# A change to a kernel

A Trainium2 kernel in Tile for eight cores. Each change is traced through the code before it is run; then its result is given, and at the end why.

## The inputs

From the reference program:

~~~python
kernel_name = 'mk_seq_postln_d1_jaxref_r4_b7ea01'
~~~

The reference program's inputs, by name, type and shape, before any split over the cores:

~~~text
L0_attn_x: bfloat16 [8, 1024, 256]
L0_attn_W_qkv: bfloat16 [16, 256, 48]
L0_attn_W_out: bfloat16 [16, 16, 256]
L0_ffn_mix_kernel: bfloat16 [3, 256]
L0_ffn_W1: bfloat16 [9, 256, 64]
L0_ffn_b1: bfloat16 [9, 64]
L0_ffn_W2: bfloat16 [9, 64, 256]
L0_ffn_b2: bfloat16 [9, 256]
L0_ffn_Wo1: bfloat16 [256, 64]
L0_ffn_bo1: bfloat16 [64]
L0_ffn_Wo2: bfloat16 [64, 9]
L0_ffn_bo2: bfloat16 [9]
L0_ffn_gamma: bfloat16 [256]
L0_ffn_beta: bfloat16 [256]
~~~

## The kernel

This version passes the check below.

~~~python
from contextlib import ExitStack
from concourse import mybir
F = mybir.dt.float32
BF = mybir.dt.bfloat16
FR = mybir.dt.float32r
I32 = mybir.dt.int32
AF = mybir.ActivationFunctionType
ALU = mybir.AluOpType
AX = mybir.AxisListType
ET = mybir.EngineType
S, D, NH, H, NP, DM = 1024, 256, 16, 16, 9, 64
CHUNKS = [(0, 25, [0, 1, 2]), (25, 24, [3, 4, 5]), (49, 15, [6, 7])]
LNBLK = [100, 128, 120]
EPS = 1e-5
NEG = -1e30
SAFE = 240.0
def input_shard_spec():
    return {"L0_attn_x": (("core_a", "core_b", "hbm"), None, None)}
def units_of_head():
    return [(kb, q) for kb in range(8) for q in range(2 * kb, 16)]
def runs_of(units):
    runs = []
    for i, (kb, q) in enumerate(units):
        if runs and runs[-1][1] == kb:
            runs[-1][3] += 1
        else:
            runs.append([i, kb, q, 1])
    return runs
def kernel(tc, ins, outs):
    nc = tc.nc
    with (
        tc.sbuf_pool(name="const", bufs=1) as cp,
        tc.sbuf_pool(name="work", bufs=2) as wp,
        tc.sbuf_pool(name="work4", bufs=4) as wq,
        tc.sbuf_pool(name="prob", bufs=5) as pp,
        ExitStack() as main,
    ):
        body(tc, nc, ins, outs[0], cp, wp, wq, pp, main)
def body(tc, nc, ins, out, cp, wp, wq, pp, main):
    x = ins["L0_attn_x"]
    mm = nc.tensor.matmul
    dve, pool, act = nc.vector, nc.gpsimd, nc.scalar
    ps = {}
    def misc(shape, dt=F):
        return ps["m"].tile(shape, dt, name="misc", tag="misc")
    x_sb = cp.tile([128, 8, D], BF, name="x_sb")
    xr = x[0].rearrange("(t p) d -> p t d", p=128)
    wraw = cp.tile([128, 2, 16, 48], BF, name="wraw")
    Wq = ins["L0_attn_W_qkv"]
    for i in range(2):
        nc.sync.dma_start(out=x_sb[:, 4 * i:4 * i + 4, :], in_=xr[:, 4 * i:4 * i + 4, :])
    for n0, n1 in ((0, 2), (2, 8)):
        for v in range(2):
            for dc in range(2):
                a, e = 8 * v + n0, 8 * v + n1
                nc.sync.dma_start(out=wraw[:, dc, a:e], in_=Wq[a:e, dc * 128:(dc + 1) * 128, :].rearrange("n p c -> p n c"))
    ld = nc.sync.dma_start
    w1b = cp.tile([128, 2, NP, DM], BF, name="w1b")
    wo1b = cp.tile([128, 2, DM], BF, name="wo1b")
    for v in range(2):
        ld(out=w1b[:, v], in_=ins["L0_ffn_W1"][:, v * 128:(v + 1) * 128, :].rearrange("n p m -> p n m"))
    ld(out=wo1b[:], in_=ins["L0_ffn_Wo1"].rearrange("(v p) m -> p v m", p=128))
    wo_sb = cp.tile([128, 2, D], BF, name="wo_sb")
    ld(out=wo_sb[:], in_=ins["L0_attn_W_out"].rearrange("n h d -> (n h) d").rearrange("(c p) d -> p c d", p=128))
    mkT = cp.tile([128, 2, 3], BF, name="mkT")
    for v in range(2):
        ld(out=mkT[:, v, :], in_=ins["L0_ffn_mix_kernel"][:, v * 128:(v + 1) * 128].rearrange("t p -> p t"))
    w2 = cp.tile([128, 5, D], BF, name="w2")
    w2f = ins["L0_ffn_W2"].rearrange("n m d -> (n m) d")
    ld(out=w2[:, 0:4, :], in_=w2f[0:512, :].rearrange("(i p) d -> p i d", p=128))
    ld(out=w2[0:64, 4, :], in_=w2f[512:576, :])
    ld(out=w2[64:73, 4, :], in_=ins["L0_ffn_b2"][:, :])
    b1b = cp.tile([128, 5], BF, name="b1b")
    b1f = ins["L0_ffn_b1"][:, :].flatten()
    ld(out=b1b[:, 0:4], in_=b1f[0:512].rearrange("(i p) -> p i", p=128))
    ld(out=b1b[0:64, 4:5], in_=b1f[512:576].unsqueeze(1))
    bo1b = cp.tile([64, 1], BF, name="bo1b")
    ld(out=bo1b[:], in_=ins["L0_ffn_bo1"][:].unsqueeze(1))
    wo2b = cp.tile([64, NP], BF, name="wo2b")
    ld(out=wo2b[:], in_=ins["L0_ffn_Wo2"][:, :])
    bo2b = cp.tile([1, NP], BF, name="bo2b")
    ld(out=bo2b[:], in_=ins["L0_ffn_bo2"][:].unsqueeze(0))
    gam = cp.tile([128, D], BF, name="gam")
    ld(out=gam[:], in_=ins["L0_ffn_gamma"][:].partition_broadcast(128))
    bet = cp.tile([1, D], BF, name="bet")
    ld(out=bet[:], in_=ins["L0_ffn_beta"][:].unsqueeze(0))
    warm = cp.tile([128, 512], BF, name="warm")
    dve.memset(warm[:], 0.0)
    idf = cp.tile([128, 128], F, name="idf")
    pool.memset(idf[:], 1.0)
    pool.affine_select(idf[:], idf[:], pattern=[[-1, 128]], compare_op=ALU.is_equal, fill=0.0, base=0, channel_multiplier=1)
    idb = cp.tile([128, 128], BF, name="idb")
    pool.memset(idb[:], 1.0)
    pool.affine_select(idb[:], idb[:], pattern=[[-1, 128]], compare_op=ALU.is_equal, fill=0.0, base=0, channel_multiplier=1)
    tiny = cp.tile([1, 2], F, name="tiny")
    act.activation(tiny[:], warm[0:1, 0:2], AF.Exp)
    head = tc.psum_pool(name="ps_head", bufs=6, reuse_waits="tile")
    ps["m"] = head.__enter__()
    warmp = tc.psum_pool(name="ps_warm", bufs=1, reuse_waits="tile")
    warmp_pool = warmp.__enter__()
    pw0 = warmp_pool.tile([128, 512], F, name="warmps")
    def keep_warm(n):
        for _ in range(n):
            mm(pw0[:], lhsT=warm[:, 0:128], rhs=warm[:], start=True, stop=True)
    keep_warm(4)
    idf4 = idf.rearrange("p (j c) -> p j c", c=32)
    mq = cp.tile([128, 1], F, name="mq")
    dve.tensor_reduce(mq[:], idf4[:, :, 0:16], axis=AX.XY, op=ALU.add)
    kone = cp.tile([128, 1], F, name="kone")
    dve.tensor_reduce(kone[:], idf4[:, :, 16:18], axis=AX.XY, op=ALU.add)
    blk = cp.tile([128, 4], BF, name="blk")
    with nc.allow_low_precision("sums of zeros and one 1"):
        dve.tensor_reduce(blk[:], idf4[:, :, :], axis=AX.X, op=ALU.add)
    negm = cp.tile([128, 128], BF, name="negm")
    pool.memset(negm[:], 0.0)
    pool.affine_select(negm[:], negm[:], pattern=[[-1, 128]], compare_op=ALU.is_ge, fill=NEG, base=0, channel_multiplier=1)
    e64 = cp.tile([128, 2, 32], BF, name="e64")
    with nc.allow_low_precision("sums of zeros and one 1"):
        dve.tensor_tensor(e64.rearrange("p h c -> p (h c)"), idb[:, 0:64], idb[:, 64:128], op=ALU.add)
    vs = cp.tile([128, 8, 16, 32], BF, name="vs")
    pool.memset(vs[:, :, :, 16:32].bitcast(F), 0.0)
    pool.memset(vs[:, :, :, 16:17], 1.0)
    sel = cp.tile([128, 2, 17], BF, name="sel")
    pool.memset(sel[:], 0.0)
    for j in range(4):
        pool.tensor_copy(sel[32 * j:32 * j + 17, j % 2, :], idb[32 * j:32 * j + 17, 32 * j:32 * j + 17])
    mdc = [cp.tile([128, 128], BF, name=f"mdc{i}") for i in range(len(CHUNKS))]
    def mask_step(ci):
        q0, w, _ = CHUNKS[ci]
        gx = wp.tile([128, 2, 2, 32], BF, name="gx", tag="gx")
        dve.memset(gx[:], 0.0)
        for h in range(2):
            dve.tensor_copy(gx[:, :, h, 0:w], idb[:, 64 * h + q0:64 * h + q0 + w].unsqueeze(1).to_broadcast([128, 2, w]))
        pm = misc([128, 128])
        mm(pm[:], lhsT=gx.rearrange("p u h c -> p (u h c)"), rhs=negm[:], start=True, stop=True)
        dve.tensor_copy(mdc[ci][:], pm[:])
    xT = cp.tile([128, 2, S], BF, name="xT")
    for hf in range(2):
        for v in range(2):
            pt = misc([128, 512], BF)
            for t in range(4):
                nc.tensor.transpose(pt[:, t * 128:(t + 1) * 128], x_sb[:, 4 * hf + t, v * 128:(v + 1) * 128], idb[:])
            (dve.tensor_copy, act.copy)[v](xT[:, v, hf * 512:(hf + 1) * 512], pt[:])
        keep_warm(2)
    wqk = cp.tile([128, 2, 4, 2, 4, 32], BF, name="wqk")
    def prep_w(eng, g):
        for c in range(2):
            for u in range(2):
                eng.tensor_copy(
                    wqk[:, :, g, c, 2 * u:2 * u + 2, :],
                    wraw.rearrange("p d (v g u) c -> p d g u v c", v=2, u=2)[:, :, g, u, :, 16 * c:16 * c + 32],
                )
    prep_w(dve, 0)
    qT = [cp.tile([128, S], BF, name=f"qT{g}") for g in range(4)]
    kT = [cp.tile([128, S], BF, name=f"kT{g}") for g in range(4)]
    qz = [[cp.tile([128, S], BF, name=f"qz{g}_{v}") for v in range(2)] for g in range(4)]
    mv2 = cp.tile([128, 2], F, name="mv2")
    for v in range(2):
        dve.tensor_reduce(mv2[:, v:v + 1], idf.rearrange("p (u v c) -> p v u c", v=2, c=32)[:, v], axis=AX.XY, op=ALU.add)
    def split_q(eng, g, h):
        for v in range(2):
            eng.tensor_scalar(qz[g][v][:, h], qT[g][:, h], mv2[:, v:v + 1], None, op0=ALU.mult)
    sq = [cp.tile([128, 2, S], BF, name=f"sq{i}") for i in range(2)]
    def proj(g, c, hf, p):
        for v in range(2):
            mm(p, lhsT=wqk[:, v, g, c].rearrange("p j c -> p (j c)"), rhs=xT[:, v, hf * 512:(hf + 1) * 512], start=(v == 0), stop=(v == 1))
    def evac_qk(g, c, hf, p):
        o = (qT, kT)[c][g][:, hf * 512:(hf + 1) * 512]
        if c == 0:
            act.activation(o, p, AF.Identity, scale=mq[:, 0:1])
        else:
            dve.tensor_scalar(o, p, mq[:, 0:1], kone[:, 0:1], op0=ALU.mult, op1=ALU.add)
    def norms(nrm, i0, i1, g):
        for i in range(i0, i1):
            mm(nrm[:, i, :], lhsT=sq[g % 2][:, i // 8, (i % 8) * 128:(i % 8 + 1) * 128], rhs=blk[:], start=True, stop=True)
    def square(g, hf):
        h = slice(hf * 512, (hf + 1) * 512)
        dve.tensor_tensor(sq[g % 2][:, 0, h], qT[g][:, h], qT[g][:, h], op=ALU.mult)
        dve.tensor_tensor(sq[g % 2][:, 1, h], kT[g][:, h], kT[g][:, h], op=ALU.mult)
    m1 = cp.tile([128, 4], F, name="m1")
    flags = [cp.tile([1, 1], I32, name=f"flag{i}") for i in range(2)]
    def set_max(g, nrm):
        dve.tensor_reduce(m1[:, g:g + 1], nrm.rearrange("p i j -> p (i j)"), axis=AX.X, op=ALU.max)
    def set_flag(i):
        pf = misc([2, 128])
        mm(pf[:], lhsT=m1[:, 2 * i:2 * i + 2], rhs=idf[:], start=True, stop=True)
        pf2 = wp.tile([2, 1], F, name="pf2", tag="pf2")
        dve.tensor_reduce(pf2[:], pf[:], axis=AX.X, op=ALU.max)
        pg = misc([1, 2])
        mm(pg[:], lhsT=pf2[:], rhs=idf[0:2, 0:2], start=True, stop=True)
        m2 = wp.tile([1, 1], F, name="m2", tag="m2")
        dve.tensor_reduce(m2[:], pg[:], axis=AX.X, op=ALU.max)
        dve.tensor_scalar(flags[i][:], m2[:], SAFE, None, op0=ALU.is_gt)
    def guard(i):
        rv = nc.values_load(flags[i][0:1, 0:1], engines={ET.PE, ET.DVE}, min_val=0, max_val=1,
                            skip_runtime_bounds_check_because="the result of a comparison, compared with 1 and not used as an address")
        with tc.If(rv == 1):
            for g in (2 * i, 2 * i + 1):
                mx = wp.tile([128, 8, 4], F, name="gmx", tag="gmx")
                mt = wp.tile([128, 1], F, name="gmt", tag="gmt")
                for j in range(4):
                    for qb in range(8):
                        n = 128 * qb + 128
                        for c in range(0, n, 512):
                            e = min(n, c + 512)
                            ps = misc([128, 512])
                            mm(ps[:, 0:e - c], lhsT=qT[g][32 * j:32 * j + 16, qb * 128:(qb + 1) * 128], rhs=kT[g][32 * j:32 * j + 16, c:e],
                               start=True, stop=True, tile_position=(32 * j, 0))
                            if e == n:
                                dve.tensor_tensor(ps[:, n - 128 - c:n - c], ps[:, n - 128 - c:n - c], negm[:], op=ALU.add)
                            dve.tensor_reduce(mx[:, qb, j:j + 1] if c == 0 else mt[:], ps[:, 0:e - c], axis=AX.X, op=ALU.max)
                            if c:
                                dve.tensor_tensor(mx[:, qb, j:j + 1], mx[:, qb, j:j + 1], mt[:], op=ALU.max)
                rr = wp.tile([128, 8, 4, 32], BF, name="grr", tag="grr")
                dve.memset(rr[:], 0.0)
                dve.tensor_scalar(rr[:, :, :, 16], mx[:], -1.0, None, op0=ALU.mult)
                dve.scalar_tensor_tensor(rr[:, :, :, 17], mx[:], -1.0, rr[:, :, :, 16], op0=ALU.mult, op1=ALU.subtract)
                for qb in range(8):
                    pt = misc([128, 128], BF)
                    nc.tensor.transpose(pt[:], rr[:, qb].rearrange("p j c -> p (j c)"), idb[:])
                    dve.tensor_tensor(qT[g][:, qb * 128:(qb + 1) * 128], qT[g][:, qb * 128:(qb + 1) * 128], pt[:], op=ALU.add)
                split_q(dve, g, slice(0, S))
    def proj_v(tt):
        p = misc([128, 2, 256])
        vps.append(p)
        for i in range(2):
            t = 2 * tt + i
            for v in range(2):
                mm(p[:, i, :], lhsT=xT[:, v, t * 128:(t + 1) * 128], rhs=wraw[:, v, :, 32:48], start=(v == 0), stop=(v == 1))
    def evac_v(t):
        (act.copy, dve.tensor_copy)[t // 2 % 2](
            vs[:, t, :, 0:16].rearrange("p (g u v) h -> p v (g u) h", u=2, v=2),
            vps[t // 2][:, t % 2].rearrange("p (v a h) -> p v a h", v=2, h=16),
        )
    vps = []
    prep_w(dve, 1)
    prep_w(pool, 2)
    prep_w(pool, 3)
    for g in range(2):
        for hf in range(2):
            h = slice(hf * 512, (hf + 1) * 512)
            for c in range(2):
                p = misc([128, 512])
                proj(g, c, hf, p[:])
                act.activation((qT, kT)[c][g][:, h], p[:], AF.Identity, scale=mq[:, 0:1], **(dict(bias=kone[:, 0:1]) if c else {}))
            square(g, hf)
            split_q(dve, g, h)
    nrm = warmp_pool.tile([128, 2, 16, 4], F, name="nrm")
    proj_v(0)
    norms(nrm[:, 0], 0, 16, 0)
    mask_step(0)
    proj_v(1)
    keep_warm(3)
    norms(nrm[:, 1], 0, 16, 1)
    dve.tensor_reduce(m1[:, 0:2], nrm.rearrange("p g i j -> p g (i j)"), axis=AX.X, op=ALU.max)
    proj_v(2)
    keep_warm(2)
    set_flag(0)
    for t in (0, 1, 2, 3):
        evac_v(t)
    proj_v(3)
    for t in (4, 5, 6, 7):
        evac_v(t)
    keep_warm(4)
    warmp.__exit__(None, None, None)
    head.__exit__(None, None, None)
    for k, nb in (("s", 2), ("b", 1), ("m", 3)):
        ps[k] = main.enter_context(tc.psum_pool(name=f"ps_{k}", bufs=nb, reuse_waits="tile"))
    guard(0)
    w1 = cp.tile([128, 2, NP * DM], FR, name="w1")
    pool.tensor_copy(w1[:], w1b.rearrange("p v n m -> p v (n m)"))
    wo1 = cp.tile([128, 2, DM], FR, name="wo1")
    pool.tensor_copy(wo1[:], wo1b[:])
    idr = cp.tile([128, 128], FR, name="idr")
    pool.tensor_copy(idr[:], idf[:])
    dg = cp.tile([128, 2, 3, 128], FR, name="dg")
    mkf = cp.tile([128, 2, 3], F, name="mkf")
    pool.tensor_copy(mkf[:], mkT[:])
    for v in range(2):
        for t in range(3):
            pool.tensor_scalar(dg[:, v, t, :], idf[:], mkf[:, v, t:t + 1], None, op0=ALU.mult)
    onesb = cp.tile([128, 2], BF, name="onesb")
    pool.memset(onesb[:], 1.0)
    oner = cp.tile([1, 128], BF, name="oner")
    pool.memset(oner[:], 1.0)
    onesf = cp.tile([1, 128], F, name="onesf")
    pool.memset(onesf[:], 1.0)
    half = cp.tile([128, 4], F, name="half")
    pool.memset(half[:], -0.5)
    cmean = cp.tile([128, 2], F, name="cmean")
    pool.memset(cmean[:], 1.0 / D)
    cmr = cp.tile([128, 2], FR, name="cmr")
    pool.tensor_copy(cmr[:], cmean[:])
    rank = cp.tile([128, 1, NP], F, name="rank")
    for i in range(NP):
        pool.memset(rank[:, 0, i:i + 1], float(NP - i))
    bo1 = cp.tile([64, 1], F, name="bo1")
    pool.tensor_copy(bo1[:], bo1b[:])
    wo2 = cp.tile([64, NP], F, name="wo2")
    pool.tensor_copy(wo2[:], wo2b[:])
    bo2 = cp.tile([1, NP], F, name="bo2")
    pool.tensor_copy(bo2[:], bo2b[:])
    x1 = cp.tile([128, 2, S + 2], FR, name="x1")
    zero2 = cp.tile([128, 2, 1], F, name="zero2")
    pool.memset(zero2[:], 0.0)
    pool.tensor_copy(x1[:, :, 0:1], zero2[:])
    pool.tensor_copy(x1[:, :, S + 1:S + 2], zero2[:])
    wmax = max(c[1] for c in CHUNKS)
    b2s = []
    for i in range(2):
        b2 = cp.tile([128, 4, wmax, 2, 16], BF, name=f"b2_{i}")
        pool.memset(b2.rearrange("p g q u a -> p (g q u a)").bitcast(F), 0.0)
        b2s.append(b2)
    hms = []
    for i in range(3):
        hm = cp.tile([128, 640], BF, name=f"hm{i}")
        pool.memset(hm[:, 576:640], 0.0)
        hms.append(hm)
    wsum = cp.tile([128, 2], F, name="wsum")
    b1f32 = cp.tile([128, 5], F, name="b1f32")
    pool.memset(b1f32[:], 0.0)
    pool.tensor_copy(b1f32[:, 0:4], b1b[:, 0:4])
    pool.tensor_copy(b1f32[0:64, 4:5], b1b[0:64, 4:5])
    b1s = cp.tile([128, 5, 16], BF, name="b1s")
    pool.memset(b1s[:], 0.0)
    for i in range(5):
        for k in range(2 if i < 4 else 1):
            pool.tensor_copy(b1s[64 * k:64 * k + 64, i, 2 * i + k:2 * i + k + 1], b1f32[64 * k:64 * k + 64, i:i + 1])
    UN = units_of_head()
    stream = []
    for ci, (q0, w, _) in enumerate(CHUNKS):
        cap = 512 // w // 2 * 2
        nt = -(-len(UN) // cap)
        U = -(-len(UN) // nt)
        U += U % 2
        tl = [UN[i:i + U] for i in range(0, len(UN), U)]
        for g in range(4):
            for i, units in enumerate(tl):
                for v in range(2):
                    stream.append(dict(ci=ci, g=g, v=v, units=units, runs=runs_of(units), first=(i == 0), last=(i == len(tl) - 1)))
    def emit_s(i):
        t = stream[i]
        q0, w, _ = CHUNKS[t["ci"]]
        g, v = t["g"], t["v"]
        s = ps["s"].tile([128, 2, 512], F, name="s", tag="s")
        first = True
        for pos, kb, qh, cnt in t["runs"]:
            for u in range(2):
                rows = slice(64 * u, 64 * u + 64)
                if qh == 2 * kb:
                    assert cnt >= 2
                    mm(
                        s[:, u, pos * w:(pos + 2) * w].rearrange("p (h c) -> p h c", c=w),
                        lhsT=mdc[t["ci"]][rows, :], rhs=e64[rows, :, 0:w],
                        start=first, stop=False, tile_position=(64 * u, 0), skip_group_check=True,
                    )
            for u in range(2):
                rows = slice(64 * u, 64 * u + 64)
                mm(
                    s[:, u, pos * w:(pos + cnt) * w],
                    lhsT=kT[g][rows, kb * 128:(kb + 1) * 128],
                    rhs=qz[g][v][rows, :].rearrange("p (a b) -> p a b", b=64)[:, qh:qh + cnt, q0:q0 + w],
                    start=(first and qh != 2 * kb), stop=True, tile_position=(64 * u, 0), skip_group_check=True,
                )
            first = False
        t["s"] = s
    def emit_e(i):
        t = stream[i]
        n = len(t["units"]) * CHUNKS[t["ci"]][1]
        p = pp.tile([128, 2, 512], BF, name="p", tag="p")
        act.activation(p[:, :, 0:n], t["s"][:, :, 0:n], AF.Exp, scale=0.25)
        t["p"] = p
    cur = {}
    def emit_av(i):
        a, b_ = stream[i], stream[i + 1]
        ci, g = a["ci"], a["g"]
        q0, w, _ = CHUNKS[ci]
        if a["first"]:
            cur["b"] = ps["b"].tile([128, 512], F, name="b", tag="b")
        b = cur["b"]
        runs = a["runs"]
        mms = [(vs, kb, qh, pos, cnt) for pos, kb, qh, cnt in runs]
        for r, (vt, kb, qh, pos, cnt) in enumerate(mms):
            for t in (a, b_):
                for u in range(2):
                    j = 2 * u + t["v"]
                    mm(
                        b[32 * j:32 * j + 32, qh * w:(qh + cnt) * w],
                        lhsT=vt[:, kb, 4 * g + j, :],
                        rhs=t["p"][:, u, pos * w:(pos + cnt) * w],
                        start=(a["first"] and r == 0), stop=(a["last"] and r == len(mms) - 1),
                        tile_position=(0, 32 * j), skip_group_check=True,
                    )
        cur["open"] = (b, 16 * w) if not a["last"] else None
        if a["last"]:
            b2 = b2s[ci % 2]
            view = b[:, 0:16 * w].rearrange("p (a b) -> p b a", b=w)
            if ci == len(CHUNKS) - 1:
                dve.tensor_copy(b2[0:64, g, 0:w, 0, :], view[0:64])
                dve.tensor_copy(b2[64:128, g, 0:w, 1, :], view[64:128])
            else:
                bb = wp.tile([128, wmax, 16], BF, name="bb", tag="bb")
                dve.tensor_copy(bb[:, 0:w, :], view)
                for u in range(2):
                    pool.tensor_copy(b2[64 * u:64 * u + 64, g, 0:w, u, :], bb[64 * u:64 * u + 64, 0:w, :])
    def post_steps(ci):
        q0, w, _ = CHUNKS[ci]
        n = 16 * w
        tok0 = 16 * q0
        b2 = b2s[ci % 2]
        L = LNBLK[ci]
        T = n // L
        st = {}
        def c_step(a, e):
            if a == 0:
                st["y"] = wp.tile([128, 2, n], FR, name="y", tag="y")
                st["yt"] = wp.tile([128, 2, n], F, name="yt", tag="yt")
            c = misc([128, e - a, 2, 17])
            for q in range(a, e):
                for g in range(4):
                    mm(c[32 * g:32 * g + 32, q - a], lhsT=b2[:, g, q].rearrange("p u a -> p (u a)"), rhs=sel[:], start=True, stop=True, tile_position=(0, 32 * g))
            r = wp.tile([128, 13, 2], F, name="r", tag="r")
            dve.reciprocal(r[:, 0:e - a, :], c[:, :, :, 16])
            dve.tensor_tensor(r[:, 0:e - a, :], r[:, 0:e - a, :], wsum[:].unsqueeze(1).to_broadcast([128, e - a, 2]), op=ALU.mult)
            dve.tensor_tensor(
                st["yt"][:, :, a * 16:e * 16].rearrange("p v (q h) -> p q v h", h=16),
                c[:, :, :, 0:16], r[:, 0:e - a, :].unsqueeze(3).to_broadcast([128, e - a, 2, 16]), op=ALU.mult)
        def y_step():
            y, yt = st["y"], st["yt"]
            ysq = wp.tile([128, 2, n], FR, name="ysq", tag="ysq")
            dve.tensor_tensor(y[:], yt[:], xT[:, :, tok0:tok0 + n], op=ALU.add)
            if over:
                act.activation(ysq[:], y[:], AF.Square)
            else:
                pool.tensor_tensor(ysq[:, 0], y[:, 0], y[:, 0], op=ALU.mult)
                dve.tensor_tensor(ysq[:, 1], y[:, 1], y[:, 1], op=ALU.mult)
            st["ysq"] = ysq
        def stat_step():
            ps = misc([128, T, 2, 2])
            for i in range(T):
                for k, src in enumerate((st["y"], st["ysq"])):
                    for v in range(2):
                        mm(ps[0:L, i, k, :], lhsT=src[:, v, i * L:(i + 1) * L], rhs=cmr[:], start=(v == 0), stop=(v == 1))
            mean = wp.tile([128, T], F, name="mean", tag="mean")
            dve.tensor_copy(mean[0:L], ps[0:L, :, 0, 0])
            var = wp.tile([128, T], F, name="var", tag="var")
            dve.tensor_tensor(var[0:L], mean[0:L], mean[0:L], op=ALU.mult)
            dve.scalar_tensor_tensor(var[0:L], ps[0:L, :, 1, 0], EPS, var[0:L], op0=ALU.add, op1=ALU.subtract)
            rr = wp.tile([128, 2, T], FR, name="rr", tag="rr")
            rs = wp.tile([128, T], F, name="rs", tag="rs")
            pool.tensor_tensor(rs[0:L], var[0:L], half[0:L, 0:T], op=ALU.pow)
            st["mean"], st["rs"], st["rr"] = mean, rs, rr
        def rr_step():
            rr, rs = st["rr"], st["rs"]
            dve.tensor_copy(rr[0:L, 0, :], rs[0:L])
            dve.scalar_tensor_tensor(rr[0:L, 1, :], st["mean"][0:L], -1.0, rs[0:L], op0=ALU.mult, op1=ALU.mult)
        def bc_step(k):
            bc = misc([128, n])
            for i in range(T):
                mm(bc[:, i * L:(i + 1) * L], lhsT=st["rr"][0:L, k, i:i + 1].to_broadcast([L, 128]), rhs=idr[0:L, 0:L], start=True, stop=True)
            if k == 0:
                dve.tensor_tensor(st["yt"][:], st["y"][:], bc[:].unsqueeze(1).to_broadcast([128, 2, n]), op=ALU.mult)
            else:
                dve.tensor_tensor(x1[:, :, 1 + tok0:1 + tok0 + n], st["yt"][:], bc[:].unsqueeze(1).to_broadcast([128, 2, n]), op=ALU.add)
        m = -(-w // (-(-w // 13)))
        steps = [(1, lambda a=a: c_step(a, min(a + m, w))) for a in range(0, w, m)]
        steps[0] = (0.75 + 0.007 * n, steps[0][1])
        return steps + [(0.8, y_step), (1.3 + 0.006 * n, stat_step), (2.4, rr_step), (0.4, lambda: bc_step(0)), (0.6, lambda: bc_step(1))]
    def ffn_steps(ci):
        tl = CHUNKS[ci][2]
        T = len(tl)
        W = 128 * T
        s0 = 128 * tl[0]
        st = {}
        def conv_step(v):
            if v == 0:
                st["xm"] = wp.tile([128, 2, W], FR, name="xm", tag="xm")
            xm = st["xm"]
            pc = misc([128, W])
            for t in range(3):
                mm(pc[:], lhsT=dg[:, v, t, :], rhs=x1[:, v, s0 + t:s0 + t + W], start=(t == 0), stop=(t == 2))
            (act.copy if over and v else dve.tensor_copy)(xm[:, v, :], pc[:])
        def o_step():
            po = misc([64, W])
            for v in range(2):
                mm(po[:], lhsT=wo1[:, v], rhs=st["xm"][:, v, :], start=(v == 0), stop=(v == 1))
            th = wp.tile([64, W], F, name="th", tag="th")
            act.activation(th[:], po[:], AF.Tanh, bias=bo1[:, 0:1])
            st["th"] = th
        def score_step():
            sc = misc([128, T, NP])
            for t in range(T):
                mm(sc[:, t, :], lhsT=st["th"][:, t * 128:(t + 1) * 128], rhs=wo2[:], start=True, stop=False)
                mm(sc[:, t, :], lhsT=onesf[:], rhs=bo2[:], start=False, stop=True)
            mx = wp.tile([128, T], F, name="mx", tag="mx")
            dve.tensor_reduce(mx[:], sc[:], axis=AX.X, op=ALU.max)
            eq = wp.tile([128, T, NP], F, name="eq", tag="eq")
            dve.tensor_tensor(eq[:], sc[:], mx[:].unsqueeze(2).to_broadcast([128, T, NP]), op=ALU.is_equal)
            dve.tensor_tensor(eq[:], eq[:], rank[:].to_broadcast([128, T, NP]), op=ALU.mult)
            dve.tensor_reduce(mx[:], eq[:], axis=AX.X, op=ALU.max)
            oh = wp.tile([128, T, NP], BF, name="oh", tag="oh")
            dve.tensor_tensor(oh[:], eq[:], mx[:].unsqueeze(2).to_broadcast([128, T, NP]), op=ALU.is_equal)
            st["oh"] = oh
            st["ob16"] = wp.tile([128, T, D], BF, name="ob16", tag="ob16")
        def h_step(t):
            oh = st["oh"]
            hm = hms[tl[t] % 3]
            pa = misc([128, 8, DM])
            for v in range(2):
                mm(pa.rearrange("p n m -> p (n m)"), lhsT=st["xm"][:, v, t * 128:(t + 1) * 128], rhs=w1[:, v, 0:512], start=(v == 0), stop=(v == 1))
            pool.tensor_copy(hm[:, 576:585], oh[:, t, :])
            dve.tensor_tensor(hm[:, 0:512].rearrange("p (n m) -> p n m", m=DM), pa[:], oh[:, t, 0:8].unsqueeze(2).to_broadcast([128, 8, DM]), op=ALU.mult)
            pb = misc([128, DM])
            for v in range(2):
                mm(pb[:], lhsT=st["xm"][:, v, t * 128:(t + 1) * 128], rhs=w1[:, v, 512:576], start=(v == 0), stop=(v == 1))
            dve.tensor_tensor(hm[:, 512:576], pb[:], oh[:, t, 8:9].to_broadcast([128, DM]), op=ALU.mult)
        def ht_step(t):
            hm = hms[tl[t] % 3]
            pt = misc([128, 5, 128], BF)
            for i in range(5):
                nc.tensor.transpose(pt[:, i, :], hm[:, i * 128:(i + 1) * 128], idb[:])
            ht = wq.tile([128, 5, 128], BF, name="ht", tag="ht")
            (act.copy if over else dve.tensor_copy)(ht[:], pt[:])
            st["ht", t] = ht
        def xt_step(t):
            px = misc([128, D])
            mm(px[:], lhsT=oner[:], rhs=bet[:], start=True, stop=False, skip_group_check=True)
            for v in range(2):
                mm(px[:, v * 128:(v + 1) * 128], lhsT=x1[:, v, 1 + s0 + t * 128:1 + s0 + (t + 1) * 128], rhs=idr[:], start=False, stop=(v == 1), skip_group_check=True)
            xtb = wq.tile([128, D], F, name="xtb", tag="xtb")
            (act.copy if over else dve.tensor_copy)(xtb[:], px[:])
            st["xtb", t] = xtb
        def z_step(t):
            z = misc([128, D])
            ht = st["ht", t]
            for v in range(2):
                mm(z[:, v * 128:(v + 1) * 128], lhsT=x1[:, v, 1 + s0 + t * 128:1 + s0 + (t + 1) * 128], rhs=idr[:], start=(v == 0), stop=False, skip_group_check=True)
            for i in range(5):
                kk = 128 if i < 4 else 73
                mm(z[:], lhsT=ht[0:kk, i, :], rhs=w2[0:kk, i, :], start=False, stop=(i == 4), skip_group_check=True)
            f = wq.tile([128, D], F, name="f", tag="f")
            bs = wq.tile([128, 6], F, name="bs", tag="bs")
            mv = wq.tile([128, 2], F, name="mv", tag="mv")
            rs = wq.tile([128, 1], F, name="rs2", tag="rs2")
            dve.bn_stats(bs[:], z[:])
            dve.bn_aggr(mv[:], bs[:])
            dve.tensor_scalar(rs[:], mv[:, 1:2], EPS, None, op0=ALU.add)
            pool.tensor_tensor(rs[:], rs[:], half[:, 0:1], op=ALU.pow)
            dve.scalar_tensor_tensor(f[:], z[:], mv[:, 0:1], gam[:], op0=ALU.subtract, op1=ALU.mult)
            st["f", t], st["rs2", t] = f, rs
        def f_step(t):
            f = st["f", t]
            dve.scalar_tensor_tensor(f[:], f[:], st["rs2", t][:, 0:1], st["xtb", t][:], op0=ALU.mult, op1=ALU.add)
            bs = wq.tile([128, 6], F, name="bs3", tag="bs3")
            mv = wq.tile([128, 2], F, name="mv3", tag="mv3")
            rs = wq.tile([128, 1], F, name="rs3", tag="rs3")
            dve.bn_stats(bs[:], f[:])
            dve.bn_aggr(mv[:], bs[:])
            dve.tensor_scalar(rs[:], mv[:, 1:2], EPS, None, op0=ALU.add)
            pool.tensor_tensor(rs[:], rs[:], half[:, 0:1], op=ALU.pow)
            st["mv3", t], st["rs3", t] = mv, rs
        def o16_step(t):
            dve.tensor_scalar(st["ob16"][:, t, :], st["f", t][:], st["mv3", t][:, 0:1], st["rs3", t][:, 0:1], op0=ALU.subtract, op1=ALU.mult)
        def send_step():
            ob16 = st["ob16"]
            ev = cp.tile([128, 8, T, D], BF, name=f"every{ci}")
            with tc.collective(replica_groups=[list(range(8))], shared_outs=[ev[:]], sems=1) as cc:
                (recv,) = cc.sems
                inc = cc.remote_dma_broadcast_einops(ev[:], ob16[:], remote_sem=recv, repeat="R p t f -> S p R t f")
                cc.wait_inc(recv, inc, acquire=[ev[:]])
            for t in range(T):
                nc.sync.dma_start(
                    out=out[:, s0 + 128 * t:s0 + 128 * (t + 1), :].rearrange("r p d -> p r d"),
                    in_=ev[:, :, t, :],
                )
        left = [T]
        def done():
            left[0] -= 1
            if not left[0]:
                send_step()
        def spawn():
            score_step()
            for t in range(T):
                chains.append([now + 1.8 + 1.5 * t, [(0, lambda t=t: h_step(t)), (0.5, lambda t=t: xt_step(t)), (1.1, lambda t=t: ht_step(t)), (1.2, lambda t=t: z_step(t)),
                                                 (2.2, lambda t=t: f_step(t)), (2.2, lambda t=t: o16_step(t)), (0, done)]])
        steps = [(1.8, lambda: conv_step(0)), (0.7, lambda: conv_step(1)), (1.2, o_step)]
        return steps + [(1.8, spawn)]
    def wsum_step():
        pw = misc([128, 4])
        for v in range(2):
            for c in range(2):
                mm(pw[:, 2 * v:2 * v + 2], lhsT=wo_sb[:, c, v * 128:(v + 1) * 128], rhs=onesb[:], start=(c == 0), stop=(c == 1))
        dve.tensor_copy(wsum[:], pw.rearrange("p (v t) -> p v t", t=2)[:, :, 0])
    def b2_step():
        pb = misc([128, D])
        for i in range(5):
            kk = 128 if i < 4 else 64
            mm(pb[64:73, :], lhsT=b1s[0:kk, i, 0:9], rhs=w2[0:kk, i, :], start=(i == 0), stop=(i == 4), tile_position=(0, 64))
        dve.tensor_tensor(w2[64:73, 4, :], pb[64:73, :], w2[64:73, 4, :], op=ALU.add)
    N = len(stream)
    chains = []
    over = False
    def proj_chain(g):
        st = {}
        def pj(hf, c):
            p = misc([128, 512])
            proj(g, c, hf, p[:])
            dve.tensor_scalar(((qT, kT)[c])[g][:, hf * 512:(hf + 1) * 512], p[:], mq[:, 0:1], kone[:, 0:1] if c else None, op0=ALU.mult, **(dict(op1=ALU.add) if c else {}))
            if c:
                square(g, hf)
            else:
                split_q(dve, g, slice(hf * 512, (hf + 1) * 512))
        def nr(a):
            if a == 0:
                st["n"] = misc([128, 16, 4])
            norms(st["n"], a, a + 8, g)
            if a:
                set_max(g, st["n"])
        return [(0.8, lambda hf=hf, c=c: pj(hf, c)) for hf in range(2) for c in range(2)] + [(1.6, lambda: nr(0)), (0, lambda: nr(8))]
    def dummy(n):
        pd = misc([128, 512])
        for _ in range(n):
            mm(pd[:], lhsT=warm[:, 0:128], rhs=warm[:], start=True, stop=True)
    def fillers(most):
        k = 0
        for ch in list(chains):
            while ch[1] and ch[0] <= now and k < most:
                f = ch[1].pop(0)[1]
                f()
                k += 1
                if ch[1]:
                    ch[0] = now + ch[1][0][0]
            if not ch[1]:
                chains.remove(ch)
        return k
    g2 = next(i for i in range(N) if stream[i]["g"] == 2)
    chains.append([0, proj_chain(2) + proj_chain(3) + [(1.0, lambda: set_flag(1))]])
    chains.append([14.0, [(0, wsum_step), (1.5, b2_step)] + [(1.5, lambda ci=ci: mask_step(ci)) for ci in range(1, len(CHUNKS))]])
    now = 0.0
    emit_s(0)
    emit_s(1)
    dummy(4)
    for t in range(N):
        now += 0.06 + 1.667e-3 * len(stream[t]["units"]) * CHUNKS[stream[t]["ci"]][1]
        emit_e(t)
        if t + 2 < N:
            if t + 2 == g2:
                guard(1)
                dummy(2)
            emit_s(t + 2)
        if t % 2 == 1:
            emit_av(t - 1)
            if stream[t]["last"] and stream[t]["g"] == 3:
                ci = stream[t]["ci"]
                steps = post_steps(ci) + ffn_steps(ci)
                chains.append([now + steps[0][0], steps])
        if not fillers(2) and t % 2 == 1:
            dummy(1)
    over = True
    while chains:
        now += 0.5
        fillers(99)
~~~

## The check

Each version is built for the chip and then run in the instruction-level simulator with its race detector on. The run must end, and the outputs must be finite and agree with the reference within bounds. A version can fail by a data race, a semaphore race, a deadlock, NaN or inf, wrong values, a read of memory that it has not written, or a refusal by the build. The simulator fills memory that was never written with NaN and refuses most reads of bytes that still belong to an earlier tile. Tile gives a tile its slot at its first write; tiles of one tag take their slots in the order in which the code first writes them, while other ready work may be reordered; a deadlock over slots is found when the kernel is built.

## Change 1, to the kernel above

~~~diff
--- before.py
+++ after.py
@@ -476,6 +476,14 @@
             if v == 0:
                 st["xm"] = wp.tile([128, 2, W], FR, name="xm", tag="xm")
             xm = st["xm"]
+            if not over:
+                ca = wp.tile([128, W], F, name="ca", tag="ca")
+                cb = wp.tile([128, W], F, name="cb", tag="cb")
+                pool.tensor_scalar(ca[:], x1[:, v, s0:s0 + W], mkf[:, v, 0:1], None, op0=ALU.mult)
+                for t in (1, 2):
+                    pool.tensor_scalar(cb[:], x1[:, v, s0 + t:s0 + t + W], mkf[:, v, t:t + 1], None, op0=ALU.mult)
+                    pool.tensor_tensor(xm[:, v, :] if t == 2 else ca[:], ca[:], cb[:], op=ALU.add)
+                return
             pc = misc([128, W])
             for t in range(3):
                 mm(pc[:], lhsT=dg[:, v, t, :], rhs=x1[:, v, s0 + t:s0 + t + W], start=(t == 0), stop=(t == 2))
@@ -583,7 +591,7 @@
             for t in range(T):
                 chains.append([now + 1.8 + 1.5 * t, [(0, lambda t=t: h_step(t)), (0.5, lambda t=t: xt_step(t)), (1.1, lambda t=t: ht_step(t)), (1.2, lambda t=t: z_step(t)),
                                                  (2.2, lambda t=t: f_step(t)), (2.2, lambda t=t: o16_step(t)), (0, done)]])
-        steps = [(1.8, lambda: conv_step(0)), (0.7, lambda: conv_step(1)), (1.2, o_step)]
+        steps = [(1.8, lambda: conv_step(0)), (0.7, lambda: conv_step(1)), (1.2 if over else 6.5, o_step)]
         return steps + [(1.8, spawn)]
     def wsum_step():
         pw = misc([128, 4])
@@ -634,7 +642,8 @@
                 chains.remove(ch)
         return k
     g2 = next(i for i in range(N) if stream[i]["g"] == 2)
-    chains.append([0, proj_chain(2) + proj_chain(3) + [(1.0, lambda: set_flag(1))]])
+    proj_g2 = proj_chain(2) + proj_chain(3) + [(1.0, lambda: set_flag(1))]
+    chains.append([0, proj_g2])
     chains.append([14.0, [(0, wsum_step), (1.5, b2_step)] + [(1.5, lambda ci=ci: mask_step(ci)) for ci in range(1, len(CHUNKS))]])
     now = 0.0
     emit_s(0)
@@ -645,6 +654,9 @@
         emit_e(t)
         if t + 2 < N:
             if t + 2 == g2:
+                for _, f in proj_g2:
+                    f()
+                proj_g2.clear()
                 guard(1)
                 dummy(2)
             emit_s(t + 2)
@@ -654,7 +666,7 @@
                 ci = stream[t]["ci"]
                 steps = post_steps(ci) + ffn_steps(ci)
                 chains.append([now + steps[0][0], steps])
-        if not fillers(2) and t % 2 == 1:
+        if (t < g2 or t % 2 == 1) and not fillers(2 if t < g2 else 4) and t % 2 == 1:
             dummy(1)
     over = True
     while chains:
~~~

### Trace

1. The diff, in order.
 - `conv_step`: when `over` is false, three taps run on GpSimd through new tags `ca` and `cb` (pool `work`, 2 slots each, [128, W] fp32) into `xm`, with no `misc` PSUM tile.
 - `steps` of `ffn_steps`: the delay before `o_step` becomes 6.5 unless `over`.
 - `proj_g2` names the list of the projection chain and is put in `chains`.
 - At `t + 2 == g2`, what is left in that list is called and then cleared, before `guard(1)`.
 - From `t = g2` on, `fillers` runs on odd t only, with up to 4 steps.

2. Arithmetic of the new convolution. `pool.tensor_scalar(ca[:], x1[:, v, s0:s0 + W], mkf[:, v, 0:1], ...)` is tap 0. At t=1, cb = tap 1 and ca = ca + cb. At t=2, cb = tap 2 and `xm[:, v, :]` receives ca + cb. The old path multiplied by `dg[:, v, t, :]`, which is idf times `mkf[:, v, t:t+1]`, over the same windows. The sum is the same, kept in fp32 until the float32r write. Tiles [0,1,2] give s0=0, W=384, so columns 0..385; column 0 is the zero written by `pool.tensor_copy(x1[:, :, 0:1], zero2[:])`, and column 385 is token 384, below the 400 that chunk 0 wrote. Chunk 2 would end at 768+2+256 = 1026 = S+2. The bounds hold.

3. Operands. All are SBUF, which suits GpSimd; the Trainium skill bars it only from PSUM. Reading float32r and writing fp32 or float32r elementwise already occurs with `y`, `yt` and `ysq`, and `mkf` is an fp32 [128,1] scalar per partition, written by Pool before the stream starts. `xm` is declared FR and is written as FR, so the matmuls in `o_step` and `h_step` receive a producer of their own dtype.

4. Do consecutive Pool instructions race? The skill warns that Q7 cores are not held together between Pool instructions when one reads partitions another core wrote. Here every operand spans partitions 0..127 with the same partition in and out, so each core meets only its own bytes. The reuse of cb at t=2 after the t=1 add reads it is also a tracked WAR on a Tile tile. Closed.

5. Is there space? The growth is 2 tags x 2 slots x 384 x 4 = 6144 bytes, so the total matters. With 32-byte padding, the `const` pool:
 - `x_sb` through `idb` 16288; small tiles, `negm`, `e64`, `vs`, `sel`, `mdc` bring 25856.
 - `xT`, `wqk` 8192; `qT`, `kT` 16384; `qz` 16384; `mv2` 32; `sq` 8192; `m1`, `flags` 96: 75136.
 - `w1` through `bo2` 9856: 84992. `x1` 8224, `zero2` 32, `b2s` 12800, `hms` 3840, the last three small tiles 224: 110112.
 - `every0..2` 12288+12288+8192: 142880.
 `work`, per slot before the change: `gx` to `grr` 2528, `bb` 800, `y`/`yt`/`ysq` 9600, `r` and statistics 256, `xm` 3072, `th` 1536, `mx`/`eq`/`oh` 224, `ob16` 1536: 19552, twice 39104. `work4`: 3520 x 4 = 14080. `prob`: 10240. Sum 206304, and with the change 212448. The skill gives 224 KiB less 16 KiB, that is 212992. It fits by a few hundred bytes; the margin is thin but positive.

6. Does the flush at g2 repeat or lose a step? For chunk 0, w=25, cap=20, 72 units give 4 tiles of 18, so a head group is 8 stream entries and g2=16, N=32+32+24=88. Each t adds 0.06+0.75015 = 0.81015. The chain runs `pj` at t=0,1,2,3, both `nr` at t=5, `pj` at 6..9, `nr` at 11 and `set_flag(1)` at t=13 (11.34 against 10.72). The guard comes at t=14, so the list is already empty and the loop does nothing. `proj_g2` is the list object the chain pops from, so a partial list would have been finished once, in order, and removed by the next `fillers`.

7. Do the steps needed later still come in time with odd-only fillers? `wsum_step` falls at t=17 (14.58), `b2_step` at 19, `mask_step(1)` at 21 and `mask_step(2)` at 23. `emit_s(32)`, the first read of `mdc[1]`, is issued at t=30. `w2` rows 64..72 and `wsum` are likewise written before any post step. Closed.

8. Could a slower chunk 0 collide with chunk 1 or 2? Chunk 0 ends at t=31, about 25.9. With steps rounded up to 1.56, `conv_step` is near 47, `o_step` near 56, `spawn` near 59 and `h_step`s 61 to 65; its tail ends soon after 70. Chunk 1's post starts at 51 and its second `bc_step` lands near 67, at the end of the stream, so its convolution probably runs with `over` true on the PE path; `spawn` follows near 78. Chunk 2 spawns near 88. `hms[tl[t] % 3]` is rewritten for tile 3 near 79, after tile 0's transposes were issued. `b2s[0]` is rewritten in chunk 2 from t=69, long after chunk 0's `c_step`s.

9. If `over` flips between `conv_step(0)` and `conv_step(1)`, `xm` gets one half from Pool and the other from PSUM; both halves are written before `o_step` reads them. The first allocation sits before the branch, so the early `return` skips nothing `xm` needs.

10. Can slots lock? `xm` of chunk 2 takes chunk 0's slot after chunk 0's `h_step`s in code order; `ob16` of chunk 2 comes after chunk 0's `send_step`. `ca` and `cb` die inside one step. The new path takes no `misc` slot, and the only `misc` tile held across steps is `st["n"]`, between adjacent `nr` calls, with three slots. Sends keep the order 0, 1, 2 on every core.

11. Weighing. No access was found without a producer or an order. The riskiest new accesses are the Pool chain through `ca` and `cb` into `xm`, closed by tile tracking and by the same-partition layout. The remaining exposure is the build's space check, with a few hundred bytes to spare. The forecast is a pass, with a refusal for space as the main alternative.

Verdict before the run: it passes the check (chance of passing: 81 in 100).

### Result

The version passed the check.

## Why change 1 passed

A near version read memory that it had not written, or went out of bounds:

~~~text
concourse.bass_interp.WorkerFailure: Worker process crashed during simulation: 1 (exit code 1), 2 (exit code 1), 3 (exit code 1), 4 (exit code 1), 5 (exit code 1), 6 (exit code 1), 7 (exit code 1), 8 (exit code 1)
Worker 1 raised RuntimeError: Attempt to read data for sbuf tensor flag1_248 (id: 56) accessed memory that's uninitialized
(The other workers' errors are in this exception's `raised`, and on stderr.)
~~~

From that version to this one:

~~~diff
--- before.py
+++ after.py
@@ -643,5 +643,6 @@
         return k
     g2 = next(i for i in range(N) if stream[i]["g"] == 2)
-    chains.append([0, proj_chain(2) + proj_chain(3) + [(1.0, lambda: set_flag(1))]])
+    proj_g2 = proj_chain(2) + proj_chain(3) + [(1.0, lambda: set_flag(1))]
+    chains.append([0, proj_g2])
     chains.append([14.0, [(0, wsum_step), (1.5, b2_step)] + [(1.5, lambda ci=ci: mask_step(ci)) for ci in range(1, len(CHUNKS))]])
     now = 0.0
@@ -654,4 +655,7 @@
         if t + 2 < N:
             if t + 2 == g2:
+                for _, f in proj_g2:
+                    f()
+                proj_g2.clear()
                 guard(1)
                 dummy(2)
@@ -663,5 +667,5 @@
                 steps = post_steps(ci) + ffn_steps(ci)
                 chains.append([now + steps[0][0], steps])
-        if t % 2 == 1 and not fillers(4):
+        if (t < g2 or t % 2 == 1) and not fillers(2 if t < g2 else 4) and t % 2 == 1:
             dummy(1)
     over = True
~~~

The place most easily broken is `guard(1)`, traced at t=14, since g2 = 16. Its `nc.values_load(flags[i][0:1, 0:1], ...)` needs `set_flag(1)` to have been emitted first, and that is the last step of a timed filler chain.

Each t adds 0.81015. In this version `t < g2` lets `fillers(2 ...)` run on every t: `pj` at t=0..3, both `nr` at 5, `pj` at 6..9, both `nr` at 11, `set_flag(1)` at 13 (11.34 against 10.72). The flag is written just before the guard.

The near version called `fillers(4)` on odd t only. The limit of 4 did not help, because the 0.8 delays allow one `pj` per visit: `pj` at 1, 3, 5, 7, both `nr` at 9, `pj` at 11 and 13. At t=14 five steps were left, `set_flag(1)` among them. Hence the message: `flag1_248` read uninitialized. The rule comes from the message and the check: a `values_load` may not read never-written bytes.

The loop `for _, f in proj_g2` is a second protection. In this version the list is already empty there, so a non-empty flush is not run.

The new Pool convolution keeps the old sum, and SBUF fits by a few hundred bytes.

On a chip. No chip run of this version is shown, and a pass in the simulator leaves that open.

The trace in hindsight. Step 6 decided it, and its counts recompute: g2 = 16, N = 88, `set_flag(1)` at t=13. Step 5's total, 212448 of about 212,800 bytes, also recounts.

Step 8 has two false times. "Chunk 2 spawns near 88": the 6.5 delay is fixed when `ffn_steps` is called with `over` still false, and the spawn comes at about 89.7. Tile 3's rewrite of `hms` "near 79" comes at about 80.2. Two more of its times are loose: chunk 0's `conv_step`s, "near 47", come at about 47.8 and 49.3, and its tail, "soon after 70", ends with the send at about 73.2. None of these alters its conclusion.

The pass settles step 5's open doubt about the build's space check. No step rested on left-out lines.

To carry over. When a change thins out the visits that emit timed steps, replay the emission clock up to the first consumer and check that the producing step, here `set_flag(1)`, has been emitted before `guard(1)` reads its tile.
